# A change to a kernel

A Trainium2 kernel in raw Bass. Each change is traced through the code before it is run; then its result is given, and at the end why.

## The inputs

From the reference program:

~~~python
kernel_name = 'mk_flamingo_gated_d1_seqx_r4_97c036'
~~~

The reference program's inputs, by name, type and shape:

~~~text
x: float32 [2, 1024, 256]
ctx_1024: float32 [2, 77, 256]
mask_BxS2_bk0: bool [2, 77]
g_xattn: float32 [1]
g_ffn: float32 [1]
L0_xattn_Wq: float32 [256, 256]
L0_xattn_bq: float32 [256]
L0_xattn_Wk: float32 [512, 256]
L0_xattn_bk: float32 [512]
L0_xattn_Wfc: float32 [256, 256]
L0_xattn_bfc: float32 [256]
L0_ffn_k0: bool [512, 1024]
L0_ffn_k1: bool [1024, 1024]
L0_ffn_k2: bool [1024, 256]
L0_ffn_s0: float32 []
L0_ffn_s1: float32 []
L0_ffn_s2: float32 []
~~~

## The kernel

This version passes the check below. Parts that the changes do not touch are left out, as marked.

~~~python
from contextlib import ExitStack
import numpy as np
import concourse.bass as bass
from concourse import mybir
P = 128
B, S, D, L, H = 2, 1024, 256, 77, 1024
CHUNK = 512
NC = B * S // CHUNK
CB = S // CHUNK
T = CHUNK // P
KD = D // P
KH = H // P
BL = B * L
HB = 2 * KH
TB = 512 // D
HALVES = T // TB
HALF = CHUNK // HALVES
W1_BY_ACT = 3
WARM_UP = 9
NF = 4
N_SCALE = 2.0 ** 10
W0_SCALE = 2.0 ** -4
W1_SCALE = 2.0 ** -10
# ... lines 24 to 32 stand in the diff
    x_rows = x.rearrange("(c p t) d -> p c t d", c=NC, p=P)
    out_rows = out.rearrange("(c p t) d -> p c t d", c=NC, p=P)
    ctx = ExitStack()
    with ctx:
        def sb(name, shape, dt=f32):
            return ctx.enter_context(nc.sbuf_tensor(name, shape, dt))
# ... lines 39 to 45 stand in the diff
        wq_sb = sb("wq_sb", [P, KD, D])
        wfcT_sb = sb("wfcT_sb", [P, KD, D])
        cols = sb("cols", [P, 6])
        bfc_sb = sb("bfc_sb", [L, D])
        mask_sb = sb("mask_sb", [P, BL], u8)
        scal = sb("scal", [P, 5])
        k0_sb = sb("k0_sb", [P, 2 * KD, H], u8)
        k1_sb = sb("k1_sb", [P, KH, H], u8)
        k2_sb = sb("k2_sb", [P, KH, D], u8)
        W0 = sb("W0", [P, KD, H], f16)
        W0_top = sb("W0_top", [P, KD, H], f16)
        W0_bottom = sb("W0_bottom", [P, KD, H], f16)
        W1 = sb("W1", [P, KH, H], f16)
        W2 = sb("W2", [P, KH, D], f16)
        ident = sb("ident", [P, P])
        ones = sb("ones", [P, P])
        wq_mean = sb("wq_mean", [P, 2, KD])
        wqc = sb("wqc", [P, KD, D])
        bq_wide = sb("bq_wide", [P, KD, P])
        KT = sb("KT", [P, B, KD, L])
        VT = sb("VT", [P, B, KD, L])
        warm_up = sb("warm_up", [P, 512], f16)
        G = sb("G", [P, KD, NC, L])
        key_bias = sb("key_bias", [P, NC, L])
        V2 = sb("V2", [L, NC, D])
        gates = sb("gates", [P, 2])
        gate_x = sb("gate_x", [P, NC])
        all_masked = sb("all_masked", [P, 4, B])
# ... lines 74 to 93 stand in the diff
        h1 = [sb(f"h1_{h}", [P, KH, CHUNK], f16) for h in ("hi", "lo")]
        h2 = [sb(f"h2_{h}", [P, KH, CHUNK], f16) for h in ("hi", "lo")]
        hid = [ctx.enter_context(nc.psum_tensor(f"hid{i}", [P, 512], f32)) for i in range(NF)]
# ... lines 97 to 110 stand in the diff
        setup_step = sem("setup_step")
        wqc_done, bq_wide_done = sem("wqc_done"), sem("bq_wide_done")
        K_mm, G_mm, qb_mm, V_mm, V2_mm = sem("K_mm"), sem("G_mm"), sem("qb_mm"), sem("V_mm"), sem("V2_mm")
        key_bias_done = sem("key_bias_done")
        KT_done, VT_done, G_done, V2_done = sem("KT_done"), sem("VT_done"), sem("G_done"), sem("V2_done")
        gates_done, weight_scale_done = sem("gates_done"), sem("weight_scale_done")
# ... lines 117 to 132 stand in the diff
        def _(sp):
            sp.dma_start(wq_sb[:], wq).then_inc(wq_in, 16)
# ... lines 135 to 155 stand in the diff
            sp.wait_ge(stored, 16 * (NC - 1 + T))
# ... lines 157 to 162 stand in the diff
            nc.gpsimd.memset(ident[:], 0.0).then_inc(ident_step, 1)
            pool.wait_ge(ident_step, 1)
            nc.gpsimd.affine_select(out=ident[:], in_=ident[:], compare_op=ALU.not_equal, fill=1.0, base=0,
                                    pattern=[[-1, P]], channel_multiplier=1).then_inc(ident_step, 1)
            pool.wait_ge(weight_scale_done, 1)
            pool.wait_ge(k0_in, 16)
            for i, part in enumerate((W0_top, W0_bottom)):
                nc.gpsimd.tensor_scalar(part[:], k0_sb[:, i * KD:(i + 1) * KD], weight_scale[:, i:i + 1], 0.0,
                                        ALU.mult, ALU.add).then_inc(W0_parts_done, 1)
            pool.wait_ge(W0_parts_done, 2)
            nc.gpsimd.tensor_tensor(W0[:], W0_top[:], W0_bottom[:], ALU.add).then_inc(W0_done, 1)
            for k in range(W1_BY_ACT, KH):
                if k in (W1_BY_ACT, KH // 2):
                    pool.wait_ge(k1_in[k // (KH // 2)], 16)
                nc.gpsimd.tensor_scalar(W1[:, k], k1_sb[:, k], weight_scale[:, 2:3], weight_scale[:, 3:4],
                                        ALU.mult, ALU.add).then_inc(W1_done, 1)
            pool.wait_ge(k2_in, 16)
# ... lines 180 to 222 stand in the diff
                    nc.scalar.activation(KT[:, b, m], ps_K[:, m], ACT.Identity,
                                         bias=cols[:, m:m + 1]).then_inc(KT_done, 1)
            def evacuate_G(b):
                act.wait_ge(G_mm, b + 1)
                for c in range(b * CB, (b + 1) * CB):
                    nc.scalar.activation(G[:, :, c], ps_G, ACT.Copy).then_inc(G_done, 1)
            def evacuate_V(b):
                act.wait_ge(V_mm, b + 1)
                for m in range(KD):
                    nc.scalar.activation(VT[:, b, m], ps_V[:, m], ACT.Identity,
                                         bias=cols[:, KD + m:KD + m + 1]).then_inc(VT_done, 1)
            def scale_W1(k):
                nc.scalar.activation(W1[:, k], k1_sb[:, k], ACT.Identity, bias=weight_scale[:, 3:4],
                                     scale=weight_scale[:, 2:3]).then_inc(W1_by_act_done, 1)
            act.wait_ge(cols_in, 16)
# ... lines 238 to 359 stand in the diff
            V.scalar_tensor_tensor(signs[:, 1], scal[:, 2:4], 0.0, signs[:, 0],
                                   ALU.is_gt, ALU.subtract).then_inc(setup_step, 1)
            dve.wait_ge(setup_step, 2)
            V.tensor_scalar(weight_scale[:, 0:1], signs[:, 1, 0:1], 2 * W0_SCALE, None, ALU.mult)
            V.tensor_scalar(weight_scale[:, 1:2], signs[:, 1, 0:1], -2 * W0_SCALE, None, ALU.mult)
            V.tensor_scalar(weight_scale[:, 2:3], signs[:, 1, 1:2], 2 * W1_SCALE, None, ALU.mult)
            V.tensor_scalar(weight_scale[:, 3:4], signs[:, 1, 1:2], -W1_SCALE, None,
                            ALU.mult).then_inc(weight_scale_done, 1)
            dve.wait_ge(wq_in, 16)
            V.reduce_sum(wq_mean[:, 0], wq_sb[:], AX.X).then_inc(setup_step, 1)
            dve.wait_ge(setup_step, 3)
            V.tensor_scalar(wq_mean[:, 1], wq_mean[:, 0], -1.0 / D, None, ALU.mult).then_inc(setup_step, 1)
            dve.wait_ge(setup_step, 4)
            for k in range(KD):
                V.tensor_scalar(wqc[:, k], wq_sb[:, k], wq_mean[:, 1, k:k + 1], None,
                                ALU.add).then_inc(wqc_done, 1)
            dve.wait_ge(cols_in, 16)
            dve.wait_ge(ones_set, 1)
            for k in range(KD):
# ... lines 379 to 384 stand in the diff
                for c in range(b * CB, (b + 1) * CB):
                    V.scalar_tensor_tensor(key_bias[:, c], mask_sb[:, b * L:(b + 1) * L], MASKED, ps_qb,
                                           ALU.mult, ALU.add).then_inc(key_bias_done, 1)
            def evacuate_V2(b):
                dve.wait_ge(V2_mm, b + 1)
                for c in range(b * CB, (b + 1) * CB):
                    V.tensor_tensor(V2[:, c], ps_V2, bfc_sb[:], ALU.add).then_inc(V2_done, 1)
# ... lines 392 to 398 stand in the diff
            V.tensor_reduce(all_masked[:, 0], mask_sb[:].rearrange("p (b l) -> p b l", b=B), AX.X,
                            ALU.min).then_inc(setup_step, 1)
            dve.wait_ge(setup_step, 6)
            V.scalar_tensor_tensor(out_gate[:, 0:1], signs[:, 2, 0:1], OUT_SCALE, signs[:, 2, 1:2],
                                   ALU.mult, ALU.mult).then_inc(setup_step, 1)
            V.tensor_scalar(all_masked[:, 1], all_masked[:, 0], -1.0, 1.0, ALU.mult, ALU.add).then_inc(setup_step, 1)
            dve.wait_ge(setup_step, 8)
            V.tensor_tensor(out_gate[:, 1:2], out_gate[:, 0:1], scal[:, 4:5], ALU.mult).then_inc(setup_step, 1)
            V.reciprocal(all_masked[:, 2], all_masked[:, 1]).then_inc(setup_step, 1)
            dve.wait_ge(setup_step, 10)
            V.tensor_tensor(all_masked[:, 3], all_masked[:, 2], all_masked[:, 2], ALU.subtract).then_inc(setup_step, 1)
            dve.wait_ge(gates_done, 1)
            V.tensor_tensor(out_gate[:, 2:3], out_gate[:, 1:2], gates[:, 1:2], ALU.mult)
            dve.wait_ge(setup_step, 11)
            for c in range(NC):
                last = V.tensor_tensor(gate_x[:, c:c + 1], all_masked[:, 3, c // CB:c // CB + 1], gates[:, 0:1],
# ... lines 415 to 506 stand in the diff
                return last
            def project_K(b):
                for m in range(KD):
                    last = product(ps_K[:, m], lambda k: wkT_sb[:, k, m * P:(m + 1) * P],
                                   lambda k: ctxT_sb[:, k, b * L:(b + 1) * L])
                last.then_inc(K_mm, 1)
            def project_V(b):
                for m in range(KD):
                    last = product(ps_V[:, m], lambda k: wvT_sb[:, k, m * P:(m + 1) * P],
                                   lambda k: ctxT_sb[:, k, b * L:(b + 1) * L])
                last.then_inc(V_mm, 1)
            def fold_keys(b):
                pe.wait_ge(KT_done, KD * (b + 1))
                for m in range(KD):
                    last = product(ps_G[:, m], lambda k: wqc[:, k, m * P:(m + 1) * P], lambda k: KT[:, b, k])
                last.then_inc(G_mm, 1)
# ... lines 523 to 527 left out
            for _ in range(WARM_UP):
                nc.tensor.matmul(hid[3][:, :], warm_up[:, 0:P], warm_up[:], start=True, stop=True)
            pe.wait_ge(ctx_in, 16)
            pe.wait_ge(wk_in, 16)
            project_K(0)
            pe.wait_ge(wv_in, 16)
            project_V(0)
            pe.wait_ge(wqc_done, KD)
# ... lines 536 to 563 stand in the diff
    a = {name: np.asarray(v) for name, v in inputs.items()}
    def tiles(m):
        return np.ascontiguousarray(m.reshape(m.shape[0] // P, P, m.shape[1]).transpose(1, 0, 2))
# ... lines 567 to 573 stand in the diff
        "wq": tiles(a["L0_xattn_Wq"]),
        "wfcT": tiles(a["L0_xattn_Wfc"].T),
        "bias_cols": np.concatenate([a["L0_xattn_bk"].reshape(-1, P).T, a["L0_xattn_bq"].reshape(-1, P).T], 1),
        "bfc": a["L0_xattn_bfc"],
        "mask": a["mask_BxS2_bk0"].reshape(BL),
        "scalars": np.concatenate([a[n].reshape(1) for n in
                                   ("g_xattn", "g_ffn", "L0_ffn_s0", "L0_ffn_s1", "L0_ffn_s2")]),
        "k0": tiles(a["L0_ffn_k0"]),
        "k1": tiles(a["L0_ffn_k1"]),
        "k2": tiles(a["L0_ffn_k2"]),
# ... lines 584 to 588 left out
    out = nc.dram_tensor("out", (B * S, D), mybir.dt.float32, kind="ExternalOutput").ap()
    flamingo_kernel(nc, *args, out)
    r = run_bass_kernel_spmd(nc, [arrays], core_ids=[0])
    return r.results[0]["out"].reshape(B, S, D)
~~~

## The check

Each version is built for the chip and then run in the instruction-level simulator with its race detector on. The run must end, and the outputs must be finite and agree with the reference within bounds. A version can fail by a data race, a semaphore race, a deadlock, NaN or inf, wrong values, a read of memory that it has not written, or a refusal by the build. The simulator fills memory that was never written with NaN and refuses most reads of bytes that still belong to an earlier tile. The race detector takes semaphore waits and drains, with what follows from them, as order. Queue order serves between TensorE's matmuls and transposes, except in the row-tile case below; on another engine it does not order a compute instruction's write after an earlier compute instruction's read, whatever the distance. It also counts as data races, when nothing orders them, two engines on one PSUM bank and 32-partition quadrant, reads included; two matmuls from different row tiles of one tiling mode into one bank and quadrant; and two Pool instructions in which different Q7 cores both read or both write the same 16 partitions, the cores being counted from each operand's start partition. A wait on an engine's compute instruction covers its earlier compute instructions. Most reads of SBUF or PSUM bytes last written under another tensor's name are refused, padding included.

## Change 1, to the kernel above

~~~diff
--- before.py
+++ after.py
@@ -24,9 +24,11 @@
 OUT_SCALE = 4.0 / (N_SCALE * W0_SCALE * W1_SCALE)
 MASKED = -1e30
 EPS = 1e-5
+STAT_STEPS = 2
 RSTD_STEPS = 5
-X1_STEP = 2 + RSTD_STEPS + HALVES + 3
-ATTEND_STEPS = 2 * (2 + RSTD_STEPS) + HALVES + 3
+QUERY_STEPS = STAT_STEPS + RSTD_STEPS
+NORM_STEPS = 4 + STAT_STEPS + RSTD_STEPS
+X1_STEP = 4
 def flamingo_kernel(nc, x, xT, ctxT, wkT, wvT, wq, wfcT, bias_cols, bfc, mask, scalars, k0, k1, k2, out):
     f32, f16, u8, i32 = mybir.dt.float32, mybir.dt.float16, mybir.dt.uint8, mybir.dt.int32
     ALU, ACT, AX = mybir.AluOpType, mybir.ActivationFunctionType, mybir.AxisListType
@@ -39,7 +41,7 @@
         def sem(name):
             return ctx.enter_context(nc.semaphore(name))
         x_sb = sb("x_sb", [P, NC, T, D])
-        xT_sb = sb("xT_sb", [P, KD, CHUNK])
+        xT_sb = sb("xT_sb", [P, HALVES, KD, HALF])
         ctxT_sb = sb("ctxT_sb", [P, KD, BL])
         wkT_sb = sb("wkT_sb", [P, KD, D])
         wvT_sb = sb("wvT_sb", [P, KD, D])
@@ -74,20 +76,25 @@
         signs = sb("signs", [P, 3, 2])
         weight_scale = sb("weight_scale", [P, 5])
         out_gate = sb("out_gate", [P, 3])
-        stats = sb("stats", [P, T, 6])
-        mean_var = sb("mean_var", [P, T, 2])
-        var_eps = sb("var_eps", [P, T])
-        std = sb("std", [P, T])
-        rstd_guess = sb("rstd_guess", [P, T])
-        newton = sb("newton", [P, 2, T])
-        wait_bearer = sb("wait_bearer", [P, 1])
-        rstd_q = sb("rstd_q", [P, T])
+        class Rows:
+            def __init__(self, name, n):
+                self.stats = sb(f"{name}_stats", [P, n, 6])
+                self.mean_var = sb(f"{name}_mean_var", [P, n, 2])
+                self.var_eps = sb(f"{name}_var_eps", [P, n])
+                self.std = sb(f"{name}_std", [P, n])
+                self.guess = sb(f"{name}_guess", [P, n])
+                self.newton = sb(f"{name}_newton", [P, 2, n])
+                self.rstd = sb(f"{name}_rstd", [P, n])
+                self.wait_bearer = sb(f"{name}_wait_bearer", [P, 2])
+                self.step = sem(f"{name}_step")
+                self.std_done = sem(f"{name}_std_done")
+        queries = Rows("queries", T)
+        norms = [Rows(f"norms{h}", TB) for h in range(HALVES)]
         scores = sb("scores", [P, T, L])
         neg_max = sb("neg_max", [P, T])
         probs = sb("probs", [P, T, L])
         prob_sum = sb("prob_sum", [P, T])
         row_scale = sb("row_scale", [P, 2, T])
-        rstd_n = sb("rstd_n", [P, T])
         probsT = sb("probsT", [L, CHUNK])
         xn = sb("xn", [P, T, D])
         nT = [sb(f"nT_{h}", [P, KD, CHUNK], f16) for h in ("hi", "lo")]
@@ -97,14 +104,15 @@
         aux = [ctx.enter_context(nc.psum_tensor(f"aux{i}", [P, 512], f32)) for i in range(4)]
         ps_K, ps_V, ps_G = (h[:, 0:L * KD].rearrange("p (a b) -> p a b", a=KD) for h in hid[0:3])
         ps_qb, ps_V2 = hid[3][:, 0:L], aux[2][0:L, 0:D]
-        ps_scores = aux[0][:, 0:T * L].rearrange("p (t l) -> p t l", t=T)
-        ps_probsT = [aux[1], aux[0]]
-        ps_nT = [aux[h][:, :].rearrange("p (k n) -> p k n", k=KD) for h in range(HALVES)]
-        ps_rows = [aux[2 + t // TB][:, (t % TB) * D:(t % TB + 1) * D] for t in range(T)]
+        ps_scores, ps_probsT, ps_rows, ps_nT = ([aux[i], aux[j]] for i, j in ((0, 3), (1, 3), (2, 3), (0, 1)))
+        ps_scores = [s[:, 0:TB * L].rearrange("p (t l) -> p t l", t=TB) for s in ps_scores]
+        ps_rows = [s[:, :].rearrange("p (t d) -> p t d", t=TB) for s in ps_rows]
+        ps_nT = [s[:, :].rearrange("p (k n) -> p k n", k=KD) for s in ps_nT]
         ctx_in, wk_in, wv_in, wq_in, wfc_in = sem("ctx_in"), sem("wk_in"), sem("wv_in"), sem("wq_in"), sem("wfc_in")
         cols_in, scal_in, mask_in, bfc_in = sem("cols_in"), sem("scal_in"), sem("mask_in"), sem("bfc_in")
         x_in = [sem(f"x_in{c}") for c in range(NC)]
-        xT_in = sem("xT_in")
+        x_in_second = sem("x_in_second")
+        xT_in = [sem(f"xT_in{h}") for h in range(HALVES)]
         k0_in, k1_in, k2_in = sem("k0_in"), [sem(f"k1_in{i}") for i in range(2)], sem("k2_in")
         ident_step = sem("ident_step")
         ones_set, warm_up_set = sem("ones_set"), sem("warm_up_set")
@@ -117,16 +125,24 @@
         W1_by_act_done = sem("W1_by_act_done")
         W0_parts_done, W0_done, W1_done, W2_done = (sem("W0_parts_done"), sem("W0_done"),
                                                      sem("W1_done"), sem("W2_done"))
-        attend_step = sem("attend_step")
-        std_done = sem("std_done")
-        scores_mm, neg_max_done, probs_done = sem("scores_mm"), sem("neg_max_done"), sem("probs_done")
-        probsT_mm, probsT_done, values_mm = sem("probsT_mm"), sem("probsT_done"), sem("values_mm")
-        xn_done, nT_mm, nT_hi_done, nT_lo_done = (sem("xn_done"), sem("nT_mm"), sem("nT_hi_done"),
-                                                  sem("nT_lo_done"))
+        def half_sems(name):
+            return [sem(f"{name}{h}") for h in range(HALVES)]
+        scores_mm, neg_max_done, probs_done = map(half_sems, ("scores_mm", "neg_max_done", "probs_done"))
+        probsT_mm, probsT_done, values_mm = map(half_sems, ("probsT_mm", "probsT_done", "values_mm"))
+        xn_done, nT_mm, nT_hi_done, nT_lo_done = map(half_sems, ("xn_done", "nT_mm", "nT_hi_done", "nT_lo_done"))
         hidden_mm, hi_done, lo_done = sem("hidden_mm"), sem("hi_done"), sem("lo_done")
         rows_mm, rows_done = sem("rows_mm"), sem("rows_done")
         stored = sem("stored")
         block = ctx.enter_context(nc.Block())
+        both = range(HALVES)
+        def tiles_of(h):
+            return range(h * TB, (h + 1) * TB)
+        def span(h):
+            return slice(h * TB, (h + 1) * TB)
+        def groups_before(c, part):
+            return HB * part if part is not None else HB * c + HB
+        def columns(part):
+            return slice(0, CHUNK) if part is None else slice(part * HALF, (part + 1) * HALF)
         def at(tensor, c):
             return tensor[:, c] if isinstance(c, int) else tensor[:, bass.ds(c, 1)]
         @block.sync
@@ -135,21 +151,31 @@
             sp.dma_start(ctxT_sb[:], ctxT).then_inc(ctx_in, 16)
             sp.dma_start(wkT_sb[:], wkT).then_inc(wk_in, 16)
             sp.dma_start(wvT_sb[:], wvT).then_inc(wv_in, 16)
-            sp.dma_start(x_sb[:, 0], x_rows[:, 0]).then_inc(x_in[0], 16)
-            sp.dma_start(xT_sb[:], xT[:, 0]).then_inc(xT_in, 16)
+            sp.dma_start(x_sb[:, 0, span(0)], x_rows[:, 0, span(0)]).then_inc(x_in[0], 16)
+            sp.dma_start(x_sb[:, 0, span(1)], x_rows[:, 0, span(1)]).then_inc(x_in_second, 16)
+            sp.dma_start(xT_sb[:, 0], xT[:, 0, 0]).then_inc(xT_in[0], 16)
             sp.dma_start(wfcT_sb[:], wfcT).then_inc(wfc_in, 16)
             sp.dma_start(k0_sb[:], k0).then_inc(k0_in, 16)
             for i in range(2):
                 part = slice(i * KH // 2, (i + 1) * KH // 2)
                 sp.dma_start(k1_sb[:, part], k1[:, part]).then_inc(k1_in[i], 16)
+            sp.dma_start(xT_sb[:, 1], xT[:, 0, 1]).then_inc(xT_in[1], 16)
             sp.dma_start(k2_sb[:], k2).then_inc(k2_in, 16)
             for c in range(1, NC):
                 sp.dma_start(x_sb[:, c], x_rows[:, c]).then_inc(x_in[c], 16)
-            with sp.Fori(0, NC - 1) as c:
-                sp.wait_ge(scores_mm, c + 1)
-                sp.dma_start(xT_sb[:], xT[:, bass.ds(c + 1, 1)]).then_inc(xT_in, 16)
+            def load_xT(c):
+                for h in both:
+                    sp.wait_ge(scores_mm[h], c)
+                    sp.dma_start(xT_sb[:, h], xT[:, c, h] if isinstance(c, int) else xT[:, bass.ds(c, 1), h])\
+                        .then_inc(xT_in[h], 16)
+            def store(c):
                 sp.wait_ge(rows_done, T * c + T)
-                sp.dma_start(out_rows[:, bass.ds(c, 1)], x_sb[:, bass.ds(c, 1)]).then_inc(stored, 16)
+                sp.dma_start(at(out_rows, c), at(x_sb, c)).then_inc(stored, 16)
+            load_xT(1)
+            store(0)
+            with sp.Fori(1, NC - 1) as c:
+                load_xT(c + 1)
+                store(c)
             for t in range(T):
                 sp.wait_ge(rows_done, T * (NC - 1) + t + 1)
                 sp.dma_start(out_rows[:, NC - 1, t], x_sb[:, NC - 1, t]).then_inc(stored, 16)
@@ -157,6 +183,8 @@
         @block.gpsimd
         def _(pool):
             nc.gpsimd.memset(warm_up[:], 0.0).then_inc(warm_up_set, 1)
+            pool.dma_start(cols[:], bias_cols).then_inc(cols_in, 16)
+            pool.dma_start(scal[:], scalars.partition_broadcast(P)).then_inc(scal_in, 16)
             pool.dma_start(mask_sb[:], mask.partition_broadcast(P)).then_inc(mask_in, 16)
             pool.dma_start(bfc_sb[:], bfc.partition_broadcast(L)).then_inc(bfc_in, 16)
             nc.gpsimd.memset(ones[:], 1.0).then_inc(ones_set, 1)
@@ -180,43 +208,49 @@
             nc.gpsimd.tensor_scalar(W2[:], k2_sb[:], 2.0, -1.0, ALU.mult, ALU.add).then_inc(W2_done, 1)
         @block.scalar
         def _(act):
-            act.dma_start(cols[:], bias_cols).then_inc(cols_in, 16)
-            act.dma_start(scal[:], scalars.partition_broadcast(P)).then_inc(scal_in, 16)
             act.preload_act_table(ACT.Sqrt)
-            def root(c, which):
-                act.wait_ge(attend_step, ATTEND_STEPS * c + (3 if which == 0 else ATTEND_STEPS - RSTD_STEPS + 1))
-                nc.scalar.activation(std[:], var_eps[:], ACT.Sqrt).then_inc(std_done, 1)
-            def exponentials(c):
-                for t in range(T):
-                    if t % TB == 0:
-                        act.wait_ge(neg_max_done, HALVES * c + t // TB + 1)
-                    nc.scalar.activation(probs[:, t], scores[:, t], ACT.Exp, bias=neg_max[:, t:t + 1], scale=1.0,
-                                         accum_out=prob_sum[:, t:t + 1]).then_inc(probs_done, 1)
-            def copy_probsT(c):
-                for h in range(HALVES):
-                    act.wait_ge(probsT_mm, HALVES * c + h + 1)
+            def root_queries(c):
+                act.wait_ge(queries.step, QUERY_STEPS * c + STAT_STEPS + 1)
+                nc.scalar.activation(queries.std[:], queries.var_eps[:], ACT.Sqrt).then_inc(queries.std_done, 1)
+            def root_norms(c, halves):
+                for h in halves:
+                    act.wait_ge(norms[h].step, NORM_STEPS * (c + 1) - RSTD_STEPS + 1)
+                    nc.scalar.activation(norms[h].std[:], norms[h].var_eps[:], ACT.Sqrt).then_inc(norms[h].std_done, 1)
+            def exponentials(c, halves):
+                for h in halves:
+                    act.wait_ge(neg_max_done[h], c + 1)
+                    for t in tiles_of(h):
+                        nc.scalar.activation(probs[:, t], scores[:, t], ACT.Exp, bias=neg_max[:, t:t + 1], scale=1.0,
+                                             accum_out=prob_sum[:, t:t + 1]).then_inc(probs_done[h], 1)
+            def copy_probsT(c, halves):
+                for h in halves:
+                    act.wait_ge(probsT_mm[h], c + 1)
                     nc.scalar.activation(probsT[:, h * HALF:(h + 1) * HALF], ps_probsT[h][0:L, 0:HALF],
-                                         ACT.Copy).then_inc(probsT_done, 1)
-            def split_hi(c):
-                for h in range(HALVES):
-                    act.wait_ge(nT_mm, HALVES * c + h + 1)
+                                         ACT.Copy).then_inc(probsT_done[h], 1)
+            def split_hi(c, halves):
+                for h in halves:
+                    act.wait_ge(nT_mm[h], c + 1)
                     nc.scalar.activation(nT[0][:, :, h * HALF:(h + 1) * HALF], ps_nT[h], ACT.Copy,
-                                         scale=N_SCALE).then_inc(nT_hi_done, 1)
-            def mlp(c, attend_next):
+                                         scale=N_SCALE).then_inc(nT_hi_done[h], 1)
+            def mlp(c, part, next_c, halves):
+                tokens = columns(part)
+                width = tokens.stop - tokens.start
                 for n in range(HB):
                     h = (h1, h2)[n // KH][0]
-                    act.wait_ge(hidden_mm, HB * c + n + 1)
-                    nc.scalar.activation(h[:, n % KH], hid[n % NF][:, :], ACT.Relu).then_inc(hi_done, 1)
-                    if attend_next and n == 8:
-                        root(c + 1, 0)
-                    if attend_next and n == 9:
-                        exponentials(c + 1)
-                    if attend_next and n == 10:
-                        copy_probsT(c + 1)
-                    if attend_next and n == 12:
-                        root(c + 1, 1)
-                    if attend_next and n == 14:
-                        split_hi(c + 1)
+                    act.wait_ge(hidden_mm, groups_before(c, part) + n + 1)
+                    nc.scalar.activation(h[:, n % KH, tokens], hid[n % NF][:, 0:width], ACT.Relu).then_inc(hi_done, 1)
+                    if halves and n == 7:
+                        if part is None:
+                            root_queries(next_c)
+                        exponentials(next_c, halves)
+                    if halves and n == 9:
+                        copy_probsT(next_c, halves)
+                    if halves and n == 12:
+                        root_norms(next_c, halves)
+                    if part == 0 and n == 14:
+                        root_queries(c + 1)
+                if halves:
+                    split_hi(next_c, halves)
             def evacuate_K(b):
                 act.wait_ge(K_mm, b + 1)
                 for m in range(KD):
@@ -238,122 +272,137 @@
             evacuate_K(0)
             evacuate_V(0)
             evacuate_G(0)
-            root(0, 0)
+            root_queries(0)
             act.preload_act_table(ACT.Exp)
             act.wait_ge(weight_scale_done, 1)
             act.wait_ge(k1_in[0], 16)
             for k in range(W1_BY_ACT - 1):
                 scale_W1(k)
-            exponentials(0)
+            exponentials(0, [0])
             act.wait_ge(scal_in, 16)
             nc.scalar.activation(gates[:], scal[:, 0:2], ACT.Tanh).then_inc(gates_done, 1)
-            copy_probsT(0)
+            copy_probsT(0, [0])
             act.preload_act_table(ACT.Sqrt)
             scale_W1(W1_BY_ACT - 1)
             evacuate_K(1)
             evacuate_V(1)
             evacuate_G(1)
-            root(0, 1)
-            split_hi(0)
-            with act.Fori(0, NC - 1) as c:
-                mlp(c, True)
-            mlp(NC - 1, False)
+            root_norms(0, [0])
+            split_hi(0, [0])
+            mlp(0, 0, 0, [1])
+            mlp(0, 1, 1, both)
+            with act.Fori(1, NC - 1) as c:
+                mlp(c, None, c + 1, both)
+            mlp(NC - 1, None, None, [])
         @block.vector
         def _(dve):
             V = nc.vector
-            def row_rstd(c, base, which, dst):
-                V.tensor_scalar(var_eps[:], mean_var[:, :, 1], EPS, None, ALU.add).then_inc(attend_step, 1)
-                dve.wait_ge(std_done, 2 * c + which + 1)
-                V.reciprocal(rstd_guess[:], std[:]).then_inc(attend_step, 1)
-                dve.wait_ge(attend_step, base + 2)
-                V.tensor_tensor(newton[:, 0], rstd_guess[:], rstd_guess[:], ALU.mult).then_inc(attend_step, 1)
-                dve.wait_ge(attend_step, base + 3)
-                V.scalar_tensor_tensor(newton[:, 1], newton[:, 0], -0.5, var_eps[:],
-                                       ALU.mult, ALU.mult).then_inc(attend_step, 1)
-                dve.wait_ge(attend_step, base + 4)
-                V.scalar_tensor_tensor(dst, newton[:, 1], 1.5, rstd_guess[:],
-                                       ALU.add, ALU.mult).then_inc(attend_step, 1)
             def tile(c, t):
                 return x_sb[:, c, t] if isinstance(c, int) else x_sb[:, bass.ds(c, 1), t]
-            def statistics(c, base):
-                for t in range(T):
-                    last = V.bn_stats(stats[:, t], tile(c, t))
-                last.then_inc(attend_step, 1)
-                dve.wait_ge(attend_step, base + 1)
-                V.tensor_copy(wait_bearer[:], scal[:, 0:1])
-                for t in range(T):
-                    last = V.bn_aggr(mean_var[:, t], stats[:, t])
-                last.then_inc(attend_step, 1)
-                dve.wait_ge(attend_step, base + 2)
+            def statistics(c, rows):
+                for r, base, tiles in rows:
+                    for i, t in enumerate(tiles):
+                        last = V.bn_stats(r.stats[:, i], tile(c, t))
+                    last.then_inc(r.step, 1)
+                for r, base, tiles in rows:
+                    dve.wait_ge(r.step, base + 1)
+                    V.tensor_copy(r.wait_bearer[:, 1:2], scal[:, 0:1])
+                    for i, t in enumerate(tiles):
+                        last = V.bn_aggr(r.mean_var[:, i], r.stats[:, i])
+                    last.then_inc(r.step, 1)
+            def row_rstd(c, rows):
+                for r, base, _ in rows:
+                    dve.wait_ge(r.step, base)
+                    V.tensor_scalar(r.var_eps[:], r.mean_var[:, :, 1], EPS, None, ALU.add).then_inc(r.step, 1)
+                for r, base, _ in rows:
+                    dve.wait_ge(r.std_done, c + 1)
+                    V.reciprocal(r.guess[:], r.std[:]).then_inc(r.step, 1)
+                for r, base, _ in rows:
+                    dve.wait_ge(r.step, base + 2)
+                    V.tensor_tensor(r.newton[:, 0], r.guess[:], r.guess[:], ALU.mult).then_inc(r.step, 1)
+                for r, base, _ in rows:
+                    dve.wait_ge(r.step, base + 3)
+                    V.scalar_tensor_tensor(r.newton[:, 1], r.newton[:, 0], -0.5, r.var_eps[:],
+                                           ALU.mult, ALU.mult).then_inc(r.step, 1)
+                for r, base, _ in rows:
+                    dve.wait_ge(r.step, base + 4)
+                    V.scalar_tensor_tensor(r.rstd[:], r.newton[:, 1], 1.5, r.guess[:],
+                                           ALU.add, ALU.mult).then_inc(r.step, 1)
             def query_rstd(c):
-                base = ATTEND_STEPS * c
-                statistics(c, base)
-                row_rstd(c, base + 2, 0, rstd_q[:])
-            def softmax_max(c):
-                base = ATTEND_STEPS * c + 2 + RSTD_STEPS
-                dve.wait_ge(attend_step, base)
-                dve.wait_ge(scores_mm, c + 1)
-                for h in range(HALVES):
-                    tiles = range(h * TB, (h + 1) * TB)
-                    for t in tiles:
-                        last = V.scalar_tensor_tensor(scores[:, t], ps_scores[:, t], rstd_q[:, t:t + 1],
-                                                      at(key_bias, c), ALU.mult, ALU.add)
-                    last.then_inc(attend_step, 1)
-                    dve.wait_ge(attend_step, base + h + 1)
-                    V.reduce_max(neg_max[:, tiles[0]:tiles[-1] + 1], scores[:, tiles[0]:tiles[-1] + 1], AX.X,
-                                 negate=True).then_inc(neg_max_done, 1)
-            def residual_and_norm(c):
-                base = ATTEND_STEPS * c + 2 + RSTD_STEPS + HALVES
-                dve.wait_ge(probs_done, T * c + T)
-                V.reciprocal(row_scale[:, 0], prob_sum[:]).then_inc(attend_step, 1)
-                dve.wait_ge(attend_step, base + 1)
-                V.tensor_scalar(row_scale[:, 1], row_scale[:, 0], gate_x[:, bass.ds(c, 1)], None,
-                                ALU.mult).then_inc(attend_step, 1)
-                dve.wait_ge(attend_step, base + 2)
-                for t in range(T):
-                    if t % TB == 0:
-                        dve.wait_ge(values_mm, HALVES * c + t // TB + 1)
-                    last = V.scalar_tensor_tensor(tile(c, t), ps_rows[t], row_scale[:, 1, t:t + 1], tile(c, t),
-                                                  ALU.mult, ALU.add)
-                last.then_inc(attend_step, 1)
-                dve.wait_ge(attend_step, base + 3)
-                V.tensor_copy(wait_bearer[:], scal[:, 0:1])
-                statistics(c, base + 3)
-                row_rstd(c, base + 5, 1, rstd_n[:])
-                dve.wait_ge(attend_step, base + 5 + RSTD_STEPS)
-                for t in range(T):
-                    V.tensor_scalar(xn[:, t], tile(c, t), mean_var[:, t, 0:1], rstd_n[:, t:t + 1],
-                                    ALU.subtract, ALU.mult).then_inc(xn_done, 1)
-            def split_lo(c):
-                for h in range(HALVES):
-                    cols_h = slice(h * HALF, (h + 1) * HALF)
-                    dve.wait_ge(nT_hi_done, HALVES * c + h + 1)
-                    V.scalar_tensor_tensor(nT[1][:, :, cols_h], ps_nT[h], N_SCALE, nT[0][:, :, cols_h],
-                                           ALU.mult, ALU.subtract).then_inc(nT_lo_done, 1)
-            def output_rows(c, t, rows):
-                V.scalar_tensor_tensor(tile(c, t), rows, out_gate[:, 2:3], tile(c, t),
-                                       ALU.mult, ALU.add).then_inc(rows_done, 1)
-            def mlp(c, attend_next):
+                statistics(c, [(queries, QUERY_STEPS * c, range(T))])
+                row_rstd(c, [(queries, QUERY_STEPS * c + STAT_STEPS, range(T))])
+            def softmax_max(c, halves):
+                dve.wait_ge(queries.step, QUERY_STEPS * (c + 1))
+                for h in halves:
+                    dve.wait_ge(scores_mm[h], c + 1)
+                    for t in tiles_of(h):
+                        last = V.scalar_tensor_tensor(scores[:, t], ps_scores[h][:, t - h * TB],
+                                                      queries.rstd[:, t:t + 1], at(key_bias, c), ALU.mult, ALU.add)
+                    last.then_inc(norms[h].step, 1)
+                    dve.wait_ge(norms[h].step, NORM_STEPS * c + 1)
+                    V.reduce_max(neg_max[:, span(h)], scores[:, span(h)], AX.X, negate=True).then_inc(neg_max_done[h], 1)
+            def residual_and_norm(c, halves):
+                base = NORM_STEPS * c
+                for h in halves:
+                    dve.wait_ge(probs_done[h], TB * c + TB)
+                    V.reciprocal(row_scale[:, 0, span(h)], prob_sum[:, span(h)]).then_inc(norms[h].step, 1)
+                for h in halves:
+                    dve.wait_ge(norms[h].step, base + 2)
+                    V.tensor_scalar(row_scale[:, 1, span(h)], row_scale[:, 0, span(h)], gate_x[:, bass.ds(c, 1)],
+                                    None, ALU.mult).then_inc(norms[h].step, 1)
+                for h in halves:
+                    dve.wait_ge(norms[h].step, base + 3)
+                    dve.wait_ge(values_mm[h], c + 1)
+                    for t in tiles_of(h):
+                        last = V.scalar_tensor_tensor(tile(c, t), ps_rows[h][:, t - h * TB], row_scale[:, 1, t:t + 1],
+                                                      tile(c, t), ALU.mult, ALU.add)
+                    last.then_inc(norms[h].step, 1)
+                for h in halves:
+                    dve.wait_ge(norms[h].step, base + X1_STEP)
+                    V.tensor_copy(norms[h].wait_bearer[:, 0:1], scal[:, 0:1])
+                statistics(c, [(norms[h], base + X1_STEP, tiles_of(h)) for h in halves])
+                row_rstd(c, [(norms[h], base + X1_STEP + STAT_STEPS, tiles_of(h)) for h in halves])
+                for h in halves:
+                    dve.wait_ge(norms[h].step, base + NORM_STEPS)
+                    for i, t in enumerate(tiles_of(h)):
+                        V.tensor_scalar(xn[:, t], tile(c, t), norms[h].mean_var[:, i, 0:1], norms[h].rstd[:, i:i + 1],
+                                        ALU.subtract, ALU.mult).then_inc(xn_done[h], 1)
+            def split_lo(c, halves):
+                for h in halves:
+                    tokens = slice(h * HALF, (h + 1) * HALF)
+                    dve.wait_ge(nT_hi_done[h], c + 1)
+                    V.scalar_tensor_tensor(nT[1][:, :, tokens], ps_nT[h], N_SCALE, nT[0][:, :, tokens],
+                                           ALU.mult, ALU.subtract).then_inc(nT_lo_done[h], 1)
+            def mlp(c, part, next_c, halves):
+                tokens = columns(part)
+                width = tokens.stop - tokens.start
                 for n in range(HB):
                     hi, lo = (h1, h2)[n // KH]
-                    dve.wait_ge(hi_done, HB * c + n + 1)
-                    V.scalar_tensor_tensor(lo[:, n % KH], hid[n % NF][:, :], 0.0, hi[:, n % KH],
+                    dve.wait_ge(hi_done, groups_before(c, part) + n + 1)
+                    V.scalar_tensor_tensor(lo[:, n % KH, tokens], hid[n % NF][:, 0:width], 0.0, hi[:, n % KH, tokens],
                                            ALU.max, ALU.subtract).then_inc(lo_done, 1)
-                    if attend_next and n == 8:
+                    if halves and n == 7:
+                        if part is None:
+                            query_rstd(next_c)
+                        softmax_max(next_c, halves)
+                    if halves and n == 10:
+                        residual_and_norm(next_c, halves)
+                    if part == 0 and n == 13:
+                        dve.wait_ge(x_in[c + 1], 16)
                         query_rstd(c + 1)
-                        softmax_max(c + 1)
-                    if attend_next and n == 11:
-                        residual_and_norm(c + 1)
-                    if attend_next and n == 14:
-                        split_lo(c + 1)
-                for t in range(T):
-                    if attend_next:
-                        if t % TB == 0:
-                            dve.wait_ge(rows_mm, HALVES * c + t // TB + 1)
-                        output_rows(c, t, ps_rows[t])
-                    else:
-                        dve.wait_ge(rows_mm, HALVES * (NC - 1) + t + 1)
-                        output_rows(c, t, hid[t][:, 0:D])
+                if halves:
+                    split_lo(next_c, halves)
+                for h in both if part is None else [part]:
+                    for i, t in enumerate(tiles_of(h)):
+                        if halves:
+                            if i == 0:
+                                dve.wait_ge(rows_mm, HALVES * c + h + 1)
+                            rows = ps_rows[h][:, i]
+                        else:
+                            dve.wait_ge(rows_mm, HALVES * c + t + 1)
+                            rows = hid[t][:, 0:D]
+                        V.scalar_tensor_tensor(tile(c, t), rows, out_gate[:, 2:3], tile(c, t),
+                                               ALU.mult, ALU.add).then_inc(rows_done, 1)
             dve.wait_ge(scal_in, 16)
             V.tensor_scalar(signs[:, 0], scal[:, 2:4], 0.0, None, ALU.is_lt).then_inc(setup_step, 1)
             dve.wait_ge(setup_step, 1)
@@ -379,6 +428,7 @@
                 V.tensor_scalar(bq_wide[:, k], ones[:], cols[:, 2 * KD + k:2 * KD + k + 1], None,
                                 ALU.mult).then_inc(bq_wide_done, 1)
             dve.wait_ge(x_in[0], 16)
+            dve.wait_ge(x_in_second, 16)
             query_rstd(0)
             def add_mask(b):
                 dve.wait_ge(qb_mm, b + 1)
@@ -392,7 +442,7 @@
             dve.wait_ge(mask_in, 16)
             add_mask(0)
             dve.wait_ge(key_bias_done, CB)
-            softmax_max(0)
+            softmax_max(0, [0])
             dve.wait_ge(bfc_in, 16)
             evacuate_V2(0)
             V.tensor_tensor(signs[:, 2], signs[:, 1], scal[:, 2:4], ALU.mult).then_inc(setup_step, 1)
@@ -415,92 +465,102 @@
                                        ALU.add)
             last.then_inc(setup_step, 1)
             dve.wait_ge(setup_step, 12)
-            residual_and_norm(0)
+            residual_and_norm(0, [0])
             add_mask(1)
             evacuate_V2(1)
-            split_lo(0)
-            for c in range(1, NC):
+            split_lo(0, [0])
+            mlp(0, 0, 0, [1])
+            dve.wait_ge(key_bias_done, NC)
+            mlp(0, 1, 1, both)
+            for c in range(2, NC):
                 dve.wait_ge(x_in[c], 16)
-            dve.wait_ge(key_bias_done, NC)
-            with dve.Fori(0, NC - 1) as c:
-                mlp(c, True)
-            mlp(NC - 1, False)
+            with dve.Fori(1, NC - 1) as c:
+                mlp(c, None, c + 1, both)
+            mlp(NC - 1, None, None, [])
         @block.tensor
         def _(pe):
-            def query_scores(c):
-                pe.wait_ge(xT_in, 16 * c + 16)
-                for t in range(T):
+            def query_scores(c, halves):
+                for h in halves:
+                    pe.wait_ge(xT_in[h], 16 * c + 16)
+                    for i in range(TB):
+                        for k in range(KD):
+                            g = G[:, k, c] if isinstance(c, int) else G[:, k, bass.ds(c, 1)]
+                            last = nc.tensor.matmul(ps_scores[h][:, i], xT_sb[:, h, k, i * P:(i + 1) * P], g,
+                                                    start=(k == 0), stop=(k == KD - 1))
+                    last.then_inc(scores_mm[h], 1)
+            def transpose_probs(c, halves):
+                for h in halves:
+                    for i, t in enumerate(tiles_of(h)):
+                        pe.wait_ge(probs_done[h], TB * c + i + 1)
+                        last = nc.tensor.transpose(ps_probsT[h][0:L, i * P:(i + 1) * P], probs[:, t], ident[:])
+                    last.then_inc(probsT_mm[h], 1)
+            def attend_values(c, halves):
+                for h in halves:
+                    pe.wait_ge(probsT_done[h], c + 1)
+                    for i, t in enumerate(tiles_of(h)):
+                        last = nc.tensor.matmul(ps_rows[h][:, i], probsT[:, t * P:(t + 1) * P], at(V2, c),
+                                                start=True, stop=True)
+                    last.then_inc(values_mm[h], 1)
+            def transpose_xn(c, halves):
+                for h in halves:
+                    pe.wait_ge(xn_done[h], TB * c + TB)
                     for k in range(KD):
-                        g = G[:, k, c] if isinstance(c, int) else G[:, k, bass.ds(c, 1)]
-                        last = nc.tensor.matmul(ps_scores[:, t], xT_sb[:, k, t * P:(t + 1) * P], g,
-                                                start=(k == 0), stop=(k == KD - 1))
-                last.then_inc(scores_mm, 1)
-            def transpose_probs(c):
-                for t in range(T):
-                    h, i = t // TB, t % TB
-                    pe.wait_ge(probs_done, T * c + t + 1)
-                    last = nc.tensor.transpose(ps_probsT[h][0:L, i * P:(i + 1) * P], probs[:, t], ident[:])
-                    if i == TB - 1:
-                        last.then_inc(probsT_mm, 1)
-            def attend_values(c):
-                for t in range(T):
-                    if t % TB == 0:
-                        pe.wait_ge(probsT_done, HALVES * c + t // TB + 1)
-                    last = nc.tensor.matmul(ps_rows[t][:, :], probsT[:, t * P:(t + 1) * P], at(V2, c),
-                                            start=True, stop=True)
-                    if t % TB == TB - 1:
-                        last.then_inc(values_mm, 1)
-            def transpose_xn(c):
-                for h in range(HALVES):
-                    pe.wait_ge(xn_done, T * c + TB * (h + 1))
-                    for k in range(KD):
-                        for i in range(TB):
-                            last = nc.tensor.transpose(ps_nT[h][:, k, i * P:(i + 1) * P],
-                                                       xn[:, h * TB + i, k * P:(k + 1) * P], ident[:])
-                    last.then_inc(nT_mm, 1)
-            def mlp(c, attend_next):
+                        for i, t in enumerate(tiles_of(h)):
+                            last = nc.tensor.transpose(ps_nT[h][:, k, i * P:(i + 1) * P], xn[:, t, k * P:(k + 1) * P],
+                                                       ident[:])
+                    last.then_inc(nT_mm[h], 1)
+            def mlp(c, part, next_c, halves):
+                before, tokens = groups_before(c, part), columns(part)
+                width = tokens.stop - tokens.start
+                own = both if part is None else [part]
                 for m in range(KH):
                     if m >= NF:
-                        pe.wait_ge(lo_done, HB * c + m - NF + 1)
-                    for part, ready in enumerate((nT_hi_done, nT_lo_done)):
+                        pe.wait_ge(lo_done, before + m - NF + 1)
+                    for i, ready in enumerate((nT_hi_done, nT_lo_done)):
                         if m == 0:
-                            pe.wait_ge(ready, HALVES * c + HALVES)
+                            for h in own:
+                                pe.wait_ge(ready[h], c + 1)
                         for k in range(KD):
-                            last = nc.tensor.matmul(hid[m % NF][:, :], W0[:, k, m * P:(m + 1) * P], nT[part][:, k],
-                                                    start=(k == 0 and part == 0), stop=(k == KD - 1 and part == 1))
+                            last = nc.tensor.matmul(hid[m % NF][:, 0:width], W0[:, k, m * P:(m + 1) * P],
+                                                    nT[i][:, k, tokens],
+                                                    start=(k == 0 and i == 0), stop=(k == KD - 1 and i == 1))
                     last.then_inc(hidden_mm, 1)
-                pe.wait_ge(W1_by_act_done, W1_BY_ACT)
-                pe.wait_ge(W1_done, KH - W1_BY_ACT)
+                if halves:
+                    query_scores(next_c, halves)
+                if part == 0:
+                    pe.wait_ge(W1_by_act_done, W1_BY_ACT)
+                    pe.wait_ge(W1_done, KH - W1_BY_ACT)
                 for m in range(KH):
-                    if attend_next and m == 1:
-                        query_scores(c + 1)
-                    if attend_next and m == 3:
-                        transpose_probs(c + 1)
-                    if attend_next and m == 4:
-                        attend_values(c + 1)
-                    if attend_next and m == 7:
-                        transpose_xn(c + 1)
-                    pe.wait_ge(lo_done, HB * c + KH + m - NF + 1)
-                    for part, ready in enumerate((hi_done, lo_done)):
+                    if halves and m == 2:
+                        transpose_probs(next_c, halves)
+                    if halves and m == 3:
+                        attend_values(next_c, halves)
+                    pe.wait_ge(lo_done, before + KH + m - NF + 1)
+                    for i, ready in enumerate((hi_done, lo_done)):
                         for k in range(KH):
                             if m == 0:
-                                pe.wait_ge(ready, HB * c + k + 1)
-                            last = nc.tensor.matmul(hid[m % NF][:, :], W1[:, k, m * P:(m + 1) * P], h1[part][:, k],
-                                                    start=(k == 0 and part == 0), stop=(k == KH - 1 and part == 1))
+                                pe.wait_ge(ready, before + k + 1)
+                            last = nc.tensor.matmul(hid[m % NF][:, 0:width], W1[:, k, m * P:(m + 1) * P],
+                                                    h1[i][:, k, tokens],
+                                                    start=(k == 0 and i == 0), stop=(k == KH - 1 and i == 1))
                     last.then_inc(hidden_mm, 1)
-                pe.wait_ge(W2_done, 1)
-                if not attend_next:
-                    pe.wait_ge(lo_done, HB * c + HB - NF + 1)
-                for t in range(T):
-                    rows = ps_rows[t] if attend_next else hid[t][:, 0:D]
-                    for part, ready in enumerate((hi_done, lo_done)):
-                        for k in range(KH):
-                            if t == 0:
-                                pe.wait_ge(ready, HB * c + KH + k + 1)
-                            last = nc.tensor.matmul(rows, h2[part][:, k, t * P:(t + 1) * P], W2[:, k],
-                                                    start=(k == 0 and part == 0), stop=(k == KH - 1 and part == 1))
-                    if not attend_next or t % TB == TB - 1:
-                        last.then_inc(rows_mm, 1)
+                if halves:
+                    transpose_xn(next_c, halves)
+                if part == 0:
+                    pe.wait_ge(W2_done, 1)
+                if not halves:
+                    pe.wait_ge(lo_done, before + HB - NF + 1)
+                for h in own:
+                    for j, t in enumerate(tiles_of(h)):
+                        rows = ps_rows[h][:, j] if halves else hid[t][:, 0:D]
+                        for i, ready in enumerate((hi_done, lo_done)):
+                            for k in range(KH):
+                                if t == own[0] * TB:
+                                    pe.wait_ge(ready, before + KH + k + 1)
+                                last = nc.tensor.matmul(rows, h2[i][:, k, t * P:(t + 1) * P], W2[:, k],
+                                                        start=(k == 0 and i == 0), stop=(k == KH - 1 and i == 1))
+                        if not halves or j == TB - 1:
+                            last.then_inc(rows_mm, 1)
             def product(dst, lhsT, rhs):
                 for k in range(KD):
                     last = nc.tensor.matmul(dst, lhsT(k), rhs(k), start=(k == 0), stop=(k == KD - 1))
@@ -536,28 +596,30 @@
             pe.wait_ge(bq_wide_done, KD)
             fold_keys(0)
             pe.wait_ge(G_done, 1)
-            query_scores(0)
+            query_scores(0, [0])
             pe.wait_ge(wfc_in, 16)
             fold_values(0)
             pe.wait_ge(ident_step, 2)
-            transpose_probs(0)
+            transpose_probs(0, [0])
             pe.wait_ge(V2_done, CB)
-            attend_values(0)
+            attend_values(0, [0])
             project_K(1)
             project_V(1)
             pe.wait_ge(G_done, CB)
             pe.wait_ge(key_bias_done, CB)
             fold_keys(1)
-            pe.wait_ge(attend_step, X1_STEP)
+            pe.wait_ge(norms[0].step, X1_STEP)
             fold_values(1)
-            transpose_xn(0)
+            transpose_xn(0, [0])
             pe.wait_ge(key_bias_done, NC)
             pe.wait_ge(V2_done, NC)
             pe.wait_ge(G_done, NC)
             pe.wait_ge(W0_done, 1)
-            with pe.Fori(0, NC - 1) as c:
-                mlp(c, True)
-            mlp(NC - 1, False)
+            mlp(0, 0, 0, [1])
+            mlp(0, 1, 1, both)
+            with pe.Fori(1, NC - 1) as c:
+                mlp(c, None, c + 1, both)
+            mlp(NC - 1, None, None, [])
 def kernel(**inputs):
     import concourse.bacc as bacc
     from concourse.bass_utils import run_bass_kernel_spmd
@@ -567,7 +629,7 @@
     x = a["x"].reshape(B * S, D)
     arrays = {
         "x": x,
-        "xT": x.reshape(NC, P, T, KD, P).transpose(4, 0, 3, 2, 1).reshape(P, NC, KD, CHUNK),
+        "xT": x.reshape(NC, P, HALVES, TB, KD, P).transpose(5, 0, 2, 4, 3, 1).reshape(P, NC, HALVES, KD, HALF),
         "ctxT": tiles(a["ctx_1024"].reshape(BL, D).T),
         "wkT": tiles(a["L0_xattn_Wk"][:D].T),
         "wvT": tiles(a["L0_xattn_Wk"][D:].T),
~~~

### Trace

1. The diff, hunk by hunk.
- Constants: QUERY_STEPS=7, NORM_STEPS=11, X1_STEP=4. Fixed: NC=4, CB=2, T=4, KD=2, KH=8, HB=16, TB=2, HALVES=2, HALF=256.
- `xT_sb` becomes [P,2,2,256]; statistics buffers and `step`/`std_done` per `Rows` (queries, norms0, norms1).
- PSUM: `ps_scores`=aux0,aux3; `ps_probsT`=aux1,aux3; `ps_rows`=aux2,aux3; `ps_nT`=aux0,aux1.
- New `x_in_second`, `xT_in[h]`, per-half semaphores; helpers.
- SP: split loads, `load_xT`, `store`.
- `cols`, `scal` loads move to Pool.
- ACT, DVE, PE: functions take halves; `mlp(0,0,0,[1])`, `mlp(0,1,1,both)`, loop 1..2, last call.
- Host layout of `xT`.

2. Group counts. `groups_before` gives 0 (part 0), 16 (part 1), then 16c+16: 32, 48, 64. Each call adds 16 to `hidden_mm`, `hi_done`, `lo_done`, so the bases are consecutive. `rows_mm`: part 0 gives 1, part 1 gives 2, c=1 gives 3,4, c=2 gives 5,6, c=3 gives 7..10. DVE waits 2c+h+1, then 6+t+1: equal. `rows_done` is 4 after both parts, matching `store(0)`. `stored` totals 3+4 DMAs as the final wait expects.

3. Step counts. `queries.step`: two from `statistics`, five from `row_rstd`; `var_eps` is the third, and `root_queries` waits 7c+3. `norms[h].step`: scores 1, reciprocal 2, scale 3, residual 4, stats 5,6, `var_eps` 7, up to 11. `root_norms` waits 11(c+1)-4 = 11c+7. The waits inside `row_rstd` use base+6, +8, +9, +10, and the final one base+11. All agree.

4. Who runs `query_rstd` and `root_queries`? c=0 in the prologue, c=1 in part 0 (DVE n=13, ACT n=14), none in part 1, c=2,3 in the loop at n=7. `std_done` counts 1..4 match c+1. Each half's functions run once per chunk: half 0 of chunk 0 in the prologue, half 1 in part 0, chunk 1 in part 1.

5. Deadlock, loop trip. PE: layer 0, then `query_scores`. ACT after Relu 7 waits `queries.step`; DVE after lo 7 runs `query_rstd`, then `softmax_max`; ACT `exponentials`. PE m=0,1 need lo 4..7 only. m=2 transposes after `probs_done`, ACT n=9 copies, PE m=3 `attend_values`. DVE n=10 needs group 10 (m=2), issued. `residual_and_norm` stops at `std_done`, which ACT gives after Relu 12. Relu 12 needs PE m=4, whose wait is `lo_done` ≥ before+8+4-4+1 = before+9, group 8, done. ACT does not wait on DVE for Relu 11, 12. PE m=5,6 need lo 9,10, done; m=7 needs lo 11, which follows once the root is given. `transpose_xn` follows `xn_done`; `split_hi`, `split_lo` follow. No cycle.

6. Part 0 extra: DVE after lo 13 waits `queries.std_done` 2; ACT gives it after Relu 14, group 14 (m=6), needing lo 10 only. It closes. `xT_in[1]` is issued by SP without waits. `load_xT(1)` waits `scores_mm[1]`≥1 from part 0, then `store(0)`; PE part 1 needs only the loads. In the SP loop `load_xT(c+1)` precedes `store(c)`, and `scores_mm[h]`≥c+1 comes from the earlier call: no cycle. Each reload waits on the matmuls reading that half.

7. aux3, the shared bank for half 1. Sequence in part 1 and in each loop call: scores write, DVE read, transpose write, ACT read, values write, DVE residual read, W2 rows write, DVE output read.
- Transpose after DVE score reads: `probs_done[1]` ← `neg_max_done[1]` ← `reduce_max`, later on DVE than the reads.
- Values after ACT's copy: `probsT_done[1]`.
- W2 rows after residual: `xn_done` waited in `transpose_xn`.
- Next `query_scores` after the previous output reads: PE has waited `lo_done` ≥ before+4 at m=7 of layer 0; that lo instruction follows the previous call's output reads in DVE order, so the wait covers them.

8. Do row tiles matter? All matmul operands start at partition 0, so the row tile is the same.

9. aux0: scores[0] and nT[0]. `transpose_xn` follows `xn_done[0]`, after the score reads. The next scores write follows waits on `nT_hi_done`, `nT_lo_done` at m=0. In part 0, `halves`=[1], aux0 is not written. In part 1, `query_scores(1,both)` writes aux0, whose readers were waited in part 0. `split_lo` waits `nT_hi_done[h]`, keeping ACT and DVE off one bank together.

10. aux1: probsT[0] and nT[1]. Part 0 writes nT[1] for chunk 0; earlier reader `copy_probsT(0,[0])` was waited through `probsT_done[0]`. Part 1 waits `ready[1]`≥1 before `transpose_probs`. Closed by those waits.

11. aux2: `ps_V2` and rows[0]. Part 0's W2 write follows `V2_done`≥NC and the residual. Part 1's `attend_values` follows DVE's part 0 output read through `lo_done`. `fold_values` is left out; its guard `norms[0].step`≥4 still marks the residual that reads aux2. W2 writes tile j=0 and 1 in one bank, DVE reads after `rows_mm` on j=1. In part 1, `own`=[1]: aux3 only.

12. SBUF `nT`. In part 0 `split_hi(0,[1])` writes columns 256..511; part 1 reads them after the wait. Part 1's `split_hi(1,both)` overwrites after `nT_mm`, which follows layer 0 in PE order. `h1`, `h2` parts use disjoint columns; at c=1 Relu writes follow `hidden_mm`, later than earlier PE reads. Lo writes follow `hi_done`.

13. hid banks at m<4 have no `lo_done` wait; the previous W2 stage waited `lo_done` up to before+16 at `t == own[0]*TB` (t=0, or 2 in part 1). In part 0 the prologue readers: `G_done`, `key_bias_done` ≥NC, and `split_hi` after `evacuate_K/V(1)` on ACT. Covered.

14. Same-engine hazards on DVE. `queries.rstd` is rewritten by `query_rstd(1)` at n=13; its readers in `softmax_max(0,[1])` precede DVE's own wait on `norms[1].step`. `stats` rewrite follows the waits on later steps. `wait_bearer` column 0 and 1 are distinct; each rewrite follows a step wait on a later instruction. `scores` rewrite follows `probs_done` waits. `probs` rewrite on ACT: earlier `copy_probsT` waited `probsT_mm`. `prob_sum` and `std`: `neg_max_done` and `step` cover earlier DVE reads. `xn` rewrite: `nT_hi_done` ← `nT_mm`.

15. In-place x. Part 0's output rows write tiles 0,1 of chunk 0, last written by the residual and read by `xn`; waits through `rows_mm` cover them. `query_rstd(0)` reads all four tiles after both `x_in[0]` and `x_in_second`. `x_in[1]` is waited before `query_rstd(1)`. `key_bias[1]` and `gate_x` exist before use; `G[:,:,0]` is ready.

16. Host layout: token = p·4 + h·2 + i; transpose gives [d, c, h, k, i, p], matching `xT_sb[:, h, k, i*P:(i+1)*P]`. `cols` and `scal` are plain Pool DMAs on their own semaphores. Semaphores grow by about 16. Table switches are placed by the compiler, per the Trainium skill page "ScalarE: Activation LUTs".

17. No count mismatch, cycle or unordered access was found. The riskiest access is `query_scores` into aux3 after the previous output reads, closed by `pe.wait_ge(lo_done, before + m - NF + 1)`. The forecast is a pass.

Verdict before the run: it passes the check (chance of passing: 77 in 100).

### Result

The version passed the check.

## Why change 1 passed

A near version failed with a data race:

~~~text
RaceCondition: Single-core race (core 0)
WRITE(wait_bearer) without proper synchronization with prior op WRITE(wait_bearer) which is DVE instruction #151, but this WRITE is only synchronized with DVE instructions through #150.
Prior Instruction I-685 : DVE TensorCopy wait:S[norms0_step]>=16 out=[dt.float32@wait_bearer_set:[[1, 128], [1, 1]]] in=[dt.float32@scal_set:[[5, 128], [1, 1]]] 
Current Instruction I-689 : DVE TensorCopy wait:S[norms1_step]>=16 out=[dt.float32@wait_bearer_set:[[1, 128], [1, 1]]] in=[dt.float32@scal_set:[[5, 128], [1, 1]]] 
~~~

From that version to this one:

~~~diff
--- before.py
+++ after.py
@@ -86,9 +86,9 @@
                 self.newton = sb(f"{name}_newton", [P, 2, n])
                 self.rstd = sb(f"{name}_rstd", [P, n])
+                self.wait_bearer = sb(f"{name}_wait_bearer", [P, 2])
                 self.step = sem(f"{name}_step")
                 self.std_done = sem(f"{name}_std_done")
         queries = Rows("queries", T)
         norms = [Rows(f"norms{h}", TB) for h in range(HALVES)]
-        wait_bearer = sb("wait_bearer", [P, 1])
         scores = sb("scores", [P, T, L])
         neg_max = sb("neg_max", [P, T])
@@ -307,5 +307,5 @@
                 for r, base, tiles in rows:
                     dve.wait_ge(r.step, base + 1)
-                    V.tensor_copy(wait_bearer[:], scal[:, 0:1])
+                    V.tensor_copy(r.wait_bearer[:, 1:2], scal[:, 0:1])
                     for i, t in enumerate(tiles):
                         last = V.bn_aggr(r.mean_var[:, i], r.stats[:, i])
@@ -360,5 +360,5 @@
                 for h in halves:
                     dve.wait_ge(norms[h].step, base + X1_STEP)
-                V.tensor_copy(wait_bearer[:], scal[:, 0:1])
+                    V.tensor_copy(norms[h].wait_bearer[:, 0:1], scal[:, 0:1])
                 statistics(c, [(norms[h], base + X1_STEP, tiles_of(h)) for h in halves])
                 row_rstd(c, [(norms[h], base + X1_STEP + STAT_STEPS, tiles_of(h)) for h in halves])
~~~

The tightest spot is the dummy write that carries a wait on VectorE. With `halves=both`, `statistics` runs the loop `for r, base, tiles in rows` twice, and each trip does a `tensor_copy` after `dve.wait_ge(r.step, base + 1)`.

In the near version both copies wrote one `wait_bearer`. For chunk 1 the wait value is 11·1+4+1 = 16, matching `norms0_step>=16` on I-685 and `norms1_step>=16` on I-689. The second wait is met by the last `bn_stats` of half 1, which stands just before the first copy. So I-689 is synchronized through #150, while the earlier write is #151. The message refuses this write after write: queue order on DVE was not taken as order.

This version gives each `Rows` its own `[P, 2]` buffer, so the two halves write different tensors. Column 0 serves `residual_and_norm` and column 1 serves `statistics`. Each column is rewritten only in the next chunk. Column 1 waits on that chunk's `bn_stats`, and column 0 on its residual, both later on DVE than the previous copy. By the check's rule, a wait on an engine's compute instruction covers its earlier compute instructions.

Both copies wrote `scal[:, 0:1]` and no printed line reads `wait_bearer`, so harm on a chip from the near version is unlikely (not run).

The trace in hindsight. Step 14 decided it: distinct columns, and each rewrite behind a step wait on a later instruction. It did not say that the buffer is also separate per `Rows`, which is the pair the message names. Step 17 ranked aux3 as the riskiest access instead.

Step 16 holds in "Semaphores grow by about 16". Removed: 13 (`xT_in`, `attend_step`, `std_done`, ten stage semaphores). Added: 29 (6 in `Rows`, `x_in_second`, 2 `xT_in`, 20 stage semaphores, ten per half). The net is 16, so the count stands exactly; 

Step 11 rested partly on the left-out `fold_values`. The pass settles that doubt for the simulator only.

To carry over. When a DVE routine is looped over several halves back to back, check every scratch or dummy destination in it. Each rewrite needs its own bytes or, after DVE's earlier reads and writes of the same bytes, either a wait met, directly or through a chain of waits on other engines, by the last of them or by a later compute instruction of DVE, or an explicit drain.
